# A change to a kernel

A Trainium2 kernel in raw Bass. Each change is traced through the code before it is run; then its result is given, and at the end why.

## The inputs

From the reference program:

~~~python
kernel_name = 'mk_decoder_preln_d1_seqx_r8_98e28b'
~~~

The reference program's inputs, by name, type and shape:

~~~text
x: float32 [64, 128, 128]
ctx_1024: float32 [64, 77, 128]
L0_attn_Wqkv: float32 [128, 384]
L0_attn_Wo: float32 [128, 128]
L0_attn_bo: float32 [128]
L0_xattn_Wq: float32 [128, 128]
L0_xattn_bq: float32 [128]
L0_xattn_Wk: float32 [128, 128]
L0_xattn_bk: float32 [128]
L0_xattn_Wv: float32 [128, 128]
L0_xattn_bv: float32 [128]
L0_xattn_Wo: float32 [128, 128]
L0_xattn_bo: float32 [128]
L0_xattn_w1: float32 [64, 3]
L0_xattn_b1: float32 [64]
L0_xattn_w2: float32 [64, 64]
L0_xattn_b2: float32 [64]
L0_xattn_w3: float32 [1, 64]
L0_xattn_b3: float32 [1]
L0_ffn_gate_w: float32 [8, 128]
L0_ffn_w_gate: float32 [512, 128]
L0_ffn_w_up: float32 [512, 128]
L0_ffn_w_down: float32 [128, 512]
L0_ffn_A1: float32 [8, 16, 128]
L0_ffn_B1: float32 [8, 512, 16]
L0_ffn_A3: float32 [8, 16, 128]
L0_ffn_B3: float32 [8, 512, 16]
L0_ffn_A2: float32 [8, 16, 512]
L0_ffn_B2: float32 [8, 128, 16]
~~~

## The kernel

This version passes the check below. Parts that the changes do not touch are left out, as marked.

~~~python
import math
import concourse.bass as bass
from concourse import mybir
from contextlib import ExitStack
F32 = mybir.dt.float32
F32R = mybir.dt.float32r
BF16 = mybir.dt.bfloat16
F16 = mybir.dt.float16
ACT = mybir.ActivationFunctionType
ALU = mybir.AluOpType
AX = mybir.AxisListType
B, T, C, H, DK = 64, 128, 128, 16, 8
QUADS, JH = 4, 4
TC = 77
EPS = 1e-5
LOG_T_MIN, LOG_T_MAX = math.log(0.1), math.log(10.0)
LIFT = 15 * 0.6931471805599453
def need(eng, sem, value):
    if isinstance(value, int) and value <= 0:
        return
    eng.wait_ge(sem, value)
# ... lines 22 to 25 left out
    identm=([128, 128], F32, "identm"), future=([128, T], F32, "future"))
CROSS_CONSTANTS = dict(
    ident=([128, 128], F32, "ident"), headmask=([128, JH], F32, "headmask"),
# ... lines 29 to 35 stand in the diff
             for name, (shape, dt, _) in constants.items()}
    return tiles, ctx.enter_context(nc.semaphore(tag + "_loaded"))
def load_constants(sp, tiles, loaded, constants, dram):
    for name, (shape, _, source) in constants.items():
# ... lines 40 to 45 stand in the diff
def row_stats(nc, X, ST, b):
    return nc.vector.bn_stats(ST[:, bass.ts(b, 6)], X[:, bass.ts(b, C)])
def inverse_std(nc, tag, X, ST, MEAN, RSTD, with_stats, load_more=None):
    ctx = ExitStack()
    with ctx:
# ... lines 51 to 59 left out
        if with_stats is not None:
            @block.sync
            def _(sp):
                for g in range(4):
                    sp.dma_start(X[:, g * 16 * C:(g + 1) * 16 * C].rearrange("t (b c) -> t b c", c=C),
                                 with_stats[g * 16:(g + 1) * 16].rearrange("b t c -> t b c")).then_inc(loaded[g], 16)
                load_more(sp)
# ... lines 67 to 71 left out
        def _(dve):
# ... lines 73 to 82 left out
            nc.vector.tensor_tensor(ve[:], m2_even, m2_odd, ALU.add).then_inc(step, 1)
# ... lines 84 to 86 left out
            nc.vector.tensor_scalar(ve[:], ve[:], 1.0 / C, EPS, ALU.mult, ALU.add).then_inc(step, 1)
            dve.wait_ge(step, 2)
            nc.vector.scalar_tensor_tensor(ve[:], t[:], 0.25, ve[:], ALU.mult, ALU.add).then_inc(step, 1)
            dve.wait_ge(rooted, 1)
            nc.vector.reciprocal(y[:], root[:]).then_inc(step, 1)
# ... lines 92 to 96 left out
            nc.vector.tensor_scalar(t[:], t[:], -0.5, 1.5, ALU.mult, ALU.add).then_inc(step, 1)
# ... lines 98 to 100 left out
def self_attention(nc, X, ST, MEAN, RSTD, constants, loaded):
    RING = 4
    ctx = ExitStack()
    with ctx:
        def sb(name, shape, dt=F32):
            return ctx.enter_context(nc.sbuf_tensor("sa_" + name, shape, dt))
        def ps(name, width):
            return ctx.enter_context(nc.psum_tensor("sa_" + name, [128, width], F32))
        def sem(name):
            return ctx.enter_context(nc.semaphore("sa_" + name))
        SQ, SK, M, O, R, L = ps("SQ", 1024), ps("SK", 1024), ps("M", 512), ps("O", 512), ps("R", 512), ps("L", 512)
# ... lines 112 to 116 left out
        shift = sb("shift", [128, 2, H, T], F32R)
# ... lines 118 to 121 left out
        qk = sb("qk", [128, 2 * C])
# ... lines 123 to 129 left out
        mT = sb("mT", [H, T], F32R)
# ... lines 131 to 135 left out
        const_set = sem("const_set")
# ... lines 137 to 164 left out
        def real(b):
            return not isinstance(b, int) or 0 <= b < B
# ... lines 167 to 176 left out
        SETS = 3
        SPLIT = 6
        @block.sync
        def _(sp):
            sp.wait_ge(const_set, SPLIT)
            def rows(b, p):
                sp.wait_ge(mT_sb, b + 1)
                need(sp, sk_ps, 2 * b - 2)
                sp.dma_start(shift[0:1, p].bitcast(F32), mT[:].bitcast(F32)).then_inc(m_row[p], 16)
# ... lines 186 to 191 left out
        def _(pool):
            nc.gpsimd.memset(VA[:], 0.0).then_inc(const_set, 1)
            pool.wait_ge(const_set, 1)
            nc.gpsimd.memset(VA[:, :, :, DK:DK + 1], 1.0).then_inc(const_set, 1)
            nc.gpsimd.memset(ones_row[:], 1.0).then_inc(const_set, 1)
# ... lines 197 to 214 left out
        def _(act):
            def xnT_copy(b):
                act.wait_ge(xnT_ps, b + 1)
                need(act, qkv_ps, b)
                nc.scalar.copy(xnT[:], M[:, 3 * C:4 * C]).then_inc(xnT_sb, 1)
            def v_copy(b, k):
                act.wait_ge(rope_part, 3 * (b + 1))
                need(act, pv_ps, 2 * b - 6)
                nc.scalar.copy(VA[:, k, :, 0:DK], M[:, 2 * C:3 * C].rearrange("k (h d) -> k h d", d=DK)).then_inc(v_sb, 1)
            def high(b, k):
                act.wait_ge(qkT_ps, b + 1)
                need(act, sk_ps, 2 * b - 6)
                nc.scalar.copy(HQK[:, k, :], M[:, 0:2 * T]).then_inc(h_ready, 1)
            def exps(b, h, k):
                act.wait_ge(sk_ps, 2 * b + h + 1)
                need(act, pv_ps, 2 * b + h - 3)
                nc.scalar.activation(P[:, 2 * (k % 2) + h, :], SK[:], ACT.Exp).then_inc(p_ready, 1)
# ... lines 232 to 235 left out
            def mT_copy(b, k, i):
# ... lines 237 to 239 left out
                nc.scalar.activation(mT[:], L[0:H, 0:T], ACT.Copy, scale=-1.0).then_inc(mT_sb, 1)
# ... lines 241 to 245 left out
            act.wait_ge(const_set, SETS)
            nc.scalar.copy(pick_row[:], identm[:]).then_inc(const_set, 1)
            for p in range(2):
                nc.scalar.copy(shift[:, p], future[:].unsqueeze(1).to_broadcast([128, H, T])).then_inc(const_set, 1)
# ... lines 250 to 268 left out
        def _(dve):
# ... lines 270 to 274 left out
            def rope(b):
# ... lines 276 to 279 left out
                nc.vector.tensor_tensor(rope_a[:], M[:, 0:2 * C], cos[:], ALU.mult).then_inc(rope_part, 1)
# ... lines 281 to 284 left out
                nc.vector.tensor_tensor(qk[:], rope_a[:], rope_b[:], ALU.add).then_inc(qk_roped, 1)
# ... lines 286 to 294 left out
            def norm(b):
                dve.wait_ge(oT_ps, b + 1)
                sums = R[:].rearrange("q (h e) -> q h e", e=32)
                nc.vector.reciprocal(rinv[:], sums[:, :, DK]).then_inc(o_rinv, 1)
# ... lines 299 to 303 left out
            def residual(b):
                dve.wait_ge(proj_ps, b + 1)
                xb = X[:, bass.ts(b, C)]
                nc.vector.tensor_tensor(xb, xb, L[:, T:T + C], ALU.add).then_inc(x_done, 1)
# ... lines 308 to 330 left out
        def _(pe):
# ... lines 332 to 334 left out
            def xn_transpose(b, p):
# ... lines 336 to 338 left out
                tr(M[:, 3 * C:4 * C], xn[:, p, :], ident[:]).then_inc(xnT_ps, 1)
            def qkv(b):
                pe.wait_ge(xnT_sb, b + 1)
                mm(M[:, 0:3 * C], xnT[:], wqkv[:], start=True, stop=True).then_inc(qkv_ps, 1)
            def qk_transpose(b):
# ... lines 344 to 346 left out
                tr(M[:, T:2 * T], qk[:, C:2 * C], ident[:]).then_inc(qkT_ps, 1)
# ... lines 348 to 408 left out
            def project(b):
                pe.wait_ge(onT_sb, b + 1)
                need(pe, x_done, b)
                pe.wait_ge(mT_sb, b + 4 if not isinstance(b, int) else min(b + 4, B))
                mm(L[:, T:T + C], ones_row[:], bo[:], start=True, stop=False)
                mm(L[:, T:T + C], onT[:], wo[:], start=False, stop=True).then_inc(proj_ps, 1)
            pe.wait_ge(loaded, ALL_LOADED)
            pe.wait_ge(const_set, SPLIT)
# ... lines 417 to 438 left out
def cross_attention(nc, X, ST, MEAN, RSTD, constants, loaded, dram):
    GROUP = 8
    SLOTS = 2 * GROUP
    ROUNDS = B // GROUP
    LAG = 11
    W = JH * TC
# ... lines 445 to 447 left out
    R8 = float(DK) ** 0.5
    ctx = ExitStack()
    with ctx:
        def sb(name, shape, dt=F32):
            return ctx.enter_context(nc.sbuf_tensor("xa_" + name, shape, dt))
        def ps(name, width):
            return ctx.enter_context(nc.psum_tensor("xa_" + name, [128, width], F32))
        def sem(name):
            return ctx.enter_context(nc.semaphore("xa_" + name))
# ... lines 457 to 466 stand in the diff
        heads = sb("heads", [128, H * TC], F32R)
        shift = sb("shift", [128, 2, JH, T], F32R)
        cx = sb("cx", [TC, 4, C])
        xn = sb("xn", [128, 2, C])
        xcT = sb("xcT", [C, T + TC])
        QK = sb("QK", [C, SLOTS, T + TC])
        HQ = sb("HQ", [C, QRING, T], F32R)
        LQ = sb("LQ", [C, QRING, T], F32R)
        HK = sb("HK", [C, SLOTS, T], F32R)
        LK = sb("LK", [C, SLOTS, T], F32R)
        VA = sb("VA", [128, VRING, 2, PART])
        KMH = sb("KMH", [C, 2, JH, TC], F32R)
        KML = sb("KML", [C, 2, JH, TC], F32R)
        qsum = sb("qsum", [C, SLOTS])
        ksum = sb("ksum", [C, SLOTS])
        mT = sb("mT", [128, SLOTS, T], F32R)
# ... lines 483 to 495 stand in the diff
        cfc = sb("cfc", [C, SLOTS])
        cfh = sb("cfh", [H, SLOTS])
# ... lines 498 to 504 left out
        rinv = sb("rinv", [128, H])
        on = sb("on", [128, C])
# ... lines 507 to 512 stand in the diff
        xn_ready = sem("xn_ready")
        xcT_ps = sem("xcT_ps")
# ... lines 515 to 517 left out
        k_sb = sem("k_sb")
# ... lines 519 to 526 left out
        mT_sb = sem("mT_sb")
        neg_ps = sem("neg_ps")
        e1_ready = sem("e1_ready")
# ... lines 530 to 540 stand in the diff
        qbl_ready = sem("qbl_ready")
        row_sb = sem("row_sb")
        m_row = [sem("m_row0"), sem("m_row1")]
# ... lines 544 to 551 left out
        onT_ps = sem("onT_ps")
        onT_sb = sem("onT_sb")
        proj_ps = sem("proj_ps")
# ... lines 555 to 562 stand in the diff
            r = (n - GROUP - 1) // GROUP
            return r if (n - GROUP - 1) % GROUP == 0 and 0 <= r < ROUNDS else None
        STEPS = range(-3, B + LAG + 3)
        def slot(b):
            return b % SLOTS
        def of_group(tile, r):
            p = r % 2
            return tile[:, p * GROUP * H:(p + 1) * GROUP * H]
        def columns(b):
            return slice(slot(b) * H, slot(b) * H + H)
        block = ctx.enter_context(nc.Block())
        @block.sync
        def _(sp):
            ctx_d = dram["ctx_1024"]
            def load(b):
                need(sp, xcT_ps, b - 3)
                sp.dma_start(cx[:, b % 4, :], ctx_d[b]).then_inc(cx_loaded[b % 4], 16)
            def rows(b):
                sp.wait_ge(row_sb, b + 1)
                need(sp, sk_ps, 2 * b - 2)
                for g in range(QUADS):
                    sp.dma_start(shift[32 * g:32 * g + 1, b % 2].bitcast(F32),
# ... lines 585 to 591 stand in the diff
                if real(n - LAG + 1):
                    rows(n - LAG + 1)
# ... lines 594 to 605 stand in the diff
            pool.wait_ge(loaded, ALL_LOADED)
            by_head = headmask[:].unsqueeze(2)
            def square(b):
# ... lines 609 to 615 stand in the diff
                                        ALU.subtract).then_inc(l_ready, 1)
                nc.gpsimd.tensor_tensor(LQ[:, q], QK[:, s, 0:T], HQ[:, q].bitcast(F32), ALU.subtract).then_inc(l_ready, 1)
            def key_masks(b):
                need(pool, sq_ps, b - 1)
                for part, (tile, keys) in enumerate(((KMH, HK), (KML, LK))):
                    if part == 1:
                        pool.wait_ge(l_ready, 2 * b + 1)
                    nc.gpsimd.tensor_tensor(tile[:, b % 2], keys[:, slot(b), 0:TC].unsqueeze(1).to_broadcast([C, JH, TC]),
                                            by_head.to_broadcast([C, JH, TC]), ALU.mult).then_inc(km_ready, 1)
            def query_masks(b):
                need(pool, sk_ps, 2 * b - 2)
                for tile, queries, ready in ((QMH, QBH, qbh_ready), (QML, QBL, qbl_ready)):
                    pool.wait_ge(ready, b + 1)
                    nc.gpsimd.tensor_tensor(tile[:, b % 2], queries[:, b % 2].unsqueeze(1).to_broadcast([C, JH, T]),
# ... lines 630 to 635 stand in the diff
                if real(n - LAG + 1):
                    query_masks(n - LAG + 1)
# ... lines 638 to 643 left out
        def _(act):
            def xcT_copy(b):
                act.wait_ge(xcT_ps, b + 1)
                need(act, qkv_ps, b)
                nc.scalar.copy(xcT[:], M[:, 512 - T - TC:512]).then_inc(xcT_sb, 1)
            def qkv_copy(b):
# ... lines 650 to 656 stand in the diff
                                     accum_out=ksum[:, s:s + 1]).then_inc(k_sb, 1)
                need(act, pv_ps, 2 * (b - VRING) + 2)
                v = M[0:TC, T + TC:2 * T + TC].rearrange("k (u e d) -> k e u d", e=2, d=DK)
                units = VA[0:TC, b % VRING, :, 0:32 * (H // 2)].rearrange("k e (u x) -> k e u x", x=32)
                nc.scalar.copy(units[:, :, :, 0:DK], v).then_inc(v_sb, 1)
            def mT_copy(b):
                act.wait_ge(mT_ps, b + 1)
                nc.scalar.activation(mT[0:H, slot(b)], O[0:H, 2 * T:3 * T], ACT.Copy, scale=-1.0).then_inc(mT_sb, 1)
            def exp_e(b):
                act.wait_ge(neg_ps, b + 1)
                need(act, z1_done, b - 1)
                need(act, e2_ready, b - 1)
                two = SQ[:, 0:1024].rearrange("q (n x) -> q n x", n=2)[:, :, 0:6 * TC]
                nc.scalar.activation(E1[:, b % 2, 0:12 * TC].rearrange("q (n x) -> q n x", n=2), two, ACT.Exp, scale=1.0 / R8)
                nc.scalar.activation(E1[:, b % 2, 12 * TC:16 * TC], SQ[:, 1024:1024 + 4 * TC], ACT.Exp,
                                     scale=1.0 / R8).then_inc(e1_ready, 1)
            def scaled(b):
                s = slot(b)
                act.wait_ge(cf_ready, 2 * (b // GROUP) + 2)
                need(act, qm_ready, 2 * b - 2)
                need(act, qbl_ready, b - 1)
                nc.scalar.activation(QBH[:, b % 2], QK[:, s, 0:T], ACT.Copy, scale=cfc[:, s:s + 1]).then_inc(qbh_ready, 1)
                if b > 0:
                    act.wait_ge(m_row[(b - 1) % 2], 64 * ((b - 1) // 2 + 1))
                nc.scalar.activation(row[:], mT[0:H, s].bitcast(F32), ACT.Copy, scale=cfh[:, s:s + 1]).then_inc(row_sb, 1)
# ... lines 682 to 687 stand in the diff
                need(act, oT_ps, b)
                nc.scalar.copy(o[:], O[:, 0:2 * T]).then_inc(o_sb, 1)
            def onT_copy(b):
                act.wait_ge(onT_ps, b + 1)
                need(act, proj_ps, b)
# ... lines 693 to 712 stand in the diff
                r = mlp_round(n)
                if real(n - LAG):
                    exps(n - LAG, 0)
                if mlp_round(n - 1) is not None and real(n + 1):
                    qkv_copy(n + 1)
                if r is not None:
                    gelu1(r)
                if real(n - LAG + 1):
                    scaled(n - LAG + 1)
                if real(n + 2) and r is None:
                    xcT_copy(n + 2)
                if real(n - LAG - 1):
                    o_copy(n - LAG - 1)
                if r is not None:
# ... lines 727 to 732 stand in the diff
                    exps(n - LAG, 1)
                if real(n - LAG - 1):
# ... lines 735 to 753 stand in the diff
                                        ALU.subtract, ALU.mult).then_inc(xn_ready, 1)
            def cast(b):
                dve.wait_ge(q_sb, b + 1)
                dve.wait_ge(k_sb, b + 1)
                need(dve, sk_ps, 2 * (b - SLOTS) + 2)
                nc.vector.tensor_copy(HK[:, slot(b), 0:TC], QK[:, slot(b), T:T + TC]).then_inc(h_ready, 1)
                need(dve, sq_ps, b - QRING + 1)
                nc.vector.tensor_copy(HQ[:, b % QRING], QK[:, slot(b), 0:T]).then_inc(h_ready, 1)
            def row_max(b):
                dve.wait_ge(sq_ps, b + 1)
                need(dve, mlp_ps, 3 * (b // GROUP - 2) + 1)
                m = FEAT[:, 1, columns(b)]
                two = SQ[:, 0:1024].rearrange("q (n x) -> q n x", n=2)[:, :, 0:6 * TC]
                nc.vector.tensor_reduce(m[:, 0:12].rearrange("q (n j) -> q n j", n=2),
                                        two.rearrange("q n (j k) -> q n j k", k=TC), AX.X, ALU.max).then_inc(max_ready, 1)
                nc.vector.tensor_reduce(m[:, 12:16], SQ[:, 1024:1024 + 4 * TC].rearrange("q (j k) -> q j k", k=TC), AX.X,
                                        ALU.max).then_inc(max_ready, 1)
            def sum_e(b):
                dve.wait_ge(e1_ready, b + 1)
                nc.vector.tensor_reduce(ZS[:, 0, columns(b)], E1[:, b % 2].rearrange("q (h k) -> q h k", k=TC), AX.X,
                                        ALU.add).then_inc(z1_done, 1)
            def sum_e2(b):
# ... lines 776 to 809 stand in the diff
                                               ALU.mult).then_inc(cf_step, 1)
                nc.vector.scalar_tensor_tensor(by_slot(cfd[:]), by_slot(CF[0:H]), 0.5,
                                               ident[0:H, 0:H].unsqueeze(1).to_broadcast([H, GROUP, H]), ALU.mult,
                                               ALU.mult).then_inc(cf_step, 1)
                dve.wait_ge(cf_step, 2 * r + 1)
                nc.vector.tensor_reduce(cfc[:, part], by_slot(cfs[:]), AX.X, ALU.add).then_inc(cf_ready, 1)
                dve.wait_ge(cf_step, 2 * r + 2)
                nc.vector.tensor_reduce(cfh[:, part], by_slot(cfd[:]), AX.X, ALU.add).then_inc(cf_ready, 1)
            def low(b):
                s = slot(b)
# ... lines 820 to 823 left out
            def norm(b):
# ... lines 825 to 828 left out
                nc.vector.reciprocal(r2, sums[:, :, :, DK]).then_inc(o_rinv, 1)
                dve.wait_ge(o_rinv, b + 1)
                need(dve, onT_ps, b)
                nc.vector.tensor_tensor(on[:].rearrange("q (u e d) -> q u e d", e=2, d=DK), sums[:, :, :, 0:DK],
                                        r2.unsqueeze(3).to_broadcast([128, H // 2, 2, DK]), ALU.mult).then_inc(o_norm, 1)
            def residual(b):
                dve.wait_ge(proj_ps, b + 1)
                xb = X[:, b * C:b * C + C]
                nc.vector.tensor_tensor(xb, xb, R[:, 3 * T:4 * T], ALU.add).then_inc(x_done, 1)
            def stats(b):
                dve.wait_ge(x_done, b + 1)
                nc.vector.bn_stats(ST[:, 6 * b:6 * b + 6], X[:, b * C:b * C + C]).then_inc(rows_done, 1)
            for n in STEPS:
# ... lines 842 to 862 stand in the diff
                    sum_e2(n - 1)
                if real(n + 3):
                    layernorm(n + 3)
                if r is not None:
# ... lines 867 to 869 left out
        def _(pe):
# ... lines 871 to 873 left out
            def xc_transpose(b, r):
                pe.wait_ge(xn_ready, b + 1)
# ... lines 876 to 882 stand in the diff
            def qkv(b):
                pe.wait_ge(xcT_sb, b + 1)
                mm(M[:, 0:T], wq[:], xcT[:, 0:T], start=True, stop=True)
                mm(M[:, T:T + TC], wk[:], xcT[:, T:T + TC], start=True, stop=True)
                mm(M[0:TC, T + TC:2 * T + TC], xcT[:, T:T + TC], wv[:], start=True, stop=True).then_inc(qkv_ps, 1)
            PARTS = ((HQ, KMH), (HQ, KML), (LQ, KMH))
            def scores(b, first_head, last_head, part, start, stop):
                g = first_head // JH
                rows = slice(32 * g, 32 * g + 32)
                queries, keys = PARTS[part]
                at = first_head // 6 * 512 + first_head % 6 * TC
                j = first_head % JH
                n = last_head - first_head
                return mm(SQ[:, at:at + n * TC], queries[rows, b % QRING],
                          keys[rows, b % 2, j:j + n].rearrange("c j k -> c (j k)"), start=start, stop=stop,
                          skip_group_check=True)
            def scores_outer(b):
# ... lines 900 to 903 left out
                for part in range(3):
# ... lines 905 to 914 left out
            def max_transpose(b):
                pe.wait_ge(max_ready, 2 * b + 2)
                need(pe, o_sb, min(b - LAG, B))
                tr(O[0:H, 2 * T:3 * T], FEAT[:, 1, columns(b)], ident[:]).then_inc(mT_ps, 1)
            def subtract_max(b):
                pe.wait_ge(mT_sb, b + 1)
                for a, n in enumerate((6, 6, 4)):
                    last = mm(SQ[:, 512 * a:512 * a + n * TC], mT[:, slot(b)], heads[:, 6 * a * TC:(6 * a + n) * TC],
                              start=False, stop=True, skip_group_check=True)
                last.then_inc(neg_ps, 1)
            def by_key(b, h):
# ... lines 926 to 929 left out
                quads = [(a, slice(32 * (2 * h + a), 32 * (2 * h + a) + 32), 32 * (2 * h + a)) for a in range(2)]
                for a, _, r in quads:
                    mm(bank(SK, a), pick[:, r // 32], shift[:, b % 2].rearrange("c j t -> c (j t)"),
                       start=True, stop=False)
                for part, (keys, queries) in enumerate(((HK, QMH), (HK, QML), (LK, QMH))):
                    for a, rows, _ in quads:
                        last = mm(bank(SK, a), keys[rows, slot(b)],
                                  queries[rows, b % 2].rearrange("c j t -> c (j t)"), start=False, stop=(part == 2))
# ... lines 938 to 943 stand in the diff
                    pe.wait_ge(mT_sb, min(b + LAG + 1, B))
                for e in range(2):
# ... lines 946 to 962 left out
            def project(b):
                pe.wait_ge(onT_sb, b + 1)
# ... lines 965 to 971 stand in the diff
                    last = mm(M[0:64, 0:128], w1s[:, f, :], of_group(FEAT[:, f], r), start=(f == 0), stop=(f == 2))
                last.then_inc(mlp_ps, 1)
            def mlp2(r):
                pe.wait_ge(mlp_act, 3 * r + 1)
                mm(M[:, 128:256], w2p[:], h1[:], start=True, stop=True).then_inc(mlp_ps, 1)
# ... lines 977 to 983 stand in the diff
            mm(R[0:1, 0:C], ones_row[:, 0:1], bo[:], start=False, stop=True).then_inc(bias_ps, 1)
            pe.wait_ge(prepared, PREPARED + 1)
            for n in STEPS:
                r = mlp_round(n)
                if real(n - LAG):
                    by_key(n - LAG, 0)
                if mlp_round(n - 1) is not None and real(n + 1):
                    qkv(n + 1)
                if real(n):
                    scores_outer(n)
                if r is not None:
# ... lines 995 to 1006 stand in the diff
                    qkv(n + 2)
                if real(n - LAG - 1):
                    o_transpose(n - LAG - 1)
                if real(n):
                    max_transpose(n)
                if r is not None:
                    mlp3(r)
                if real(n - LAG):
                    by_key(n - LAG, 1)
                if real(n):
                    subtract_max(n)
                if real(n + 2) and r is not None:
                    xc_transpose(n + 2, r)
                if real(n - LAG - 1):
                    on_transpose(n - LAG - 1)
                if real(n - LAG):
                    pv(n - LAG, 0)
FFN_WEIGHTS = dict(
    w1=([C, 512], "L0_ffn_w_gate", 1.0), w3=([C, 512], "L0_ffn_w_up", 1.0),
    b1=([C, 512], "L0_ffn_B1", 2.0), b3=([C, 512], "L0_ffn_B3", 2.0),
    a=([C, 256], "a13", 1.0), r=([C, 4, 256], "down_a2", 1.0), b2=([C, C], "L0_ffn_B2", 2.0))
# ... lines 1028 to 1033 left out
def load_ffn(sp, tiles, dram):
    raw, plain, loaded = tiles
    for n, (_, source, _) in FFN_WEIGHTS.items():
        sp.dma_start(raw[n][:], dram[source]).then_inc(loaded, 16)
    for n, (_, _, source) in FFN_CONSTANTS.items():
        sp.dma_start(plain[n][:], dram[source]).then_inc(loaded, 16)
def split_ffn(nc, outer, tiles):
# ... lines 1041 to 1044 left out
    with ctx:
# ... lines 1046 to 1049 left out
        def _(act):
            act.wait_ge(loaded, 16 * (len(FFN_WEIGHTS) + len(FFN_CONSTANTS)))
            for n, (_, _, scale) in FFN_WEIGHTS.items():
                nc.scalar.activation(hi[n][:], raw[n][:], ACT.Copy, scale=scale).then_inc(high, 1)
# ... lines 1054 to 1061 left out
def expert_ffn(nc, psum, X, MEAN, RSTD, hi, lo, plain, out_dram):
# ... lines 1063 to 1065 left out
    NT = NB * T
# ... lines 1067 to 1069 left out
    with ctx:
        def sb(name, shape, dt=F32):
            return ctx.enter_context(nc.sbuf_tensor("ff_" + name, shape, dt))
        def sem(name):
            return ctx.enter_context(nc.semaphore("ff_" + name))
# ... lines 1075 to 1082 left out
        M = sb("M", [128, 2, NT])
# ... lines 1084 to 1144 left out
        def real(g):
            return not isinstance(g, int) or 0 <= g < G
# ... lines 1147 to 1150 left out
        def _(sp):
            with sp.Fori(0, G) as g:
                sp.wait_ge(x_done, g + 1)
# ... lines 1154 to 1157 left out
            sp.wait_ge(stored, 16 * B)
        @block.gpsimd
        def _(pool):
            def slot_sum(g):
                pool.wait_ge(zt_done, NB * g + NB)
                need(pool, zT_ps, g)
                nc.gpsimd.tensor_tensor(zz[:], zt[:, :, 0, :], zt[:, :, 1, :], ALU.add).then_inc(zz_done, 1)
# ... lines 1165 to 1180 left out
        def _(act):
# ... lines 1182 to 1193 left out
            def masks(g):
                act.wait_ge(mask_ps, g + 1)
                need(act, z_done, 4 * g)
                nc.scalar.copy(M[:].rearrange("r s n -> r (s n)"), BF[:, 0:NT].bitcast(BF16)).then_inc(mask_sb, 1)
            def gate_odds(g):
                act.wait_ge(route, ROUTE * g + ROUTE)
                need(act, wt_ready, 2 * g)
                nc.scalar.activation(th[:], gap[:], ACT.Tanh, scale=0.5).then_inc(th_ready, 1)
# ... lines 1202 to 1244 left out
        def _(dve):
# ... lines 1246 to 1262 left out
            def ranks(g):
# ... lines 1264 to 1274 left out
                nc.vector.tensor_tensor(eq, eq, tri[:].rearrange("n e j -> n (e j)").unsqueeze(1)
                                        .to_broadcast([128, NB, E8 * E8]), ALU.mult).then_inc(route, 1)
                dve.wait_ge(route, at + 6)
                nc.vector.tensor_tensor(above[:], above[:], equal[:], ALU.add).then_inc(route, 1)
                dve.wait_ge(route, at + 7)
                nc.vector.tensor_reduce(rank[:], above[:], AX.X, ALU.add).then_inc(route, 1)
                dve.wait_ge(route, at + 8)
            def picks(g):
# ... lines 1283 to 1290 left out
                nc.vector.tensor_copy(ohx[:].rearrange("n s b e r -> n (s b e) r"),
                                      pick[:].rearrange("n s b e -> n (s b e)").unsqueeze(2)
                                      .to_broadcast([128, 2 * NB * E8, R])).then_inc(route, 1)
# ... lines 1294 to 1296 left out
                nc.vector.tensor_reduce(gap[:], ahead_by[:], AX.X, ALU.add).then_inc(route, 1)
                nc.vector.tensor_scalar(second[:], rank[:], 1.0, None, ALU.is_equal).then_inc(route, 1)
            def slot_weights(g, p):
                dve.wait_ge(th_ready, g + 1)
                nc.vector.tensor_scalar(wt[:, p, 0], th[:], -0.5, 0.5, ALU.mult, ALU.add).then_inc(wt_ready, 1)
                nc.vector.tensor_scalar(wt[:, p, 1], th[:], 0.5, 0.5, ALU.mult, ALU.add).then_inc(wt_ready, 1)
# ... lines 1303 to 1328 left out
            def residual_y(g, p):
                for s in range(2):
                    for n in range(NB):
                        xb = X[:, bass.ds((NB * g + n) * C, C)]
                        nc.vector.scalar_tensor_tensor(xb, Y[n][:, s * 2 * C:s * 2 * C + C], wt[:, p, s, n:n + 1], xb,
                                                       ALU.mult, ALU.add).then_inc(y_step, 1)
# ... lines 1335 to 1339 left out
            def residual_z(g):
                dve.wait_ge(extra_ps, g + 1)
                xg = X[:, bass.ds(g * (NB * C), NB * C)]
                nc.vector.tensor_tensor(xg, xg, BS[:, NT:NT + NB * C], ALU.add).then_inc(x_done, 1)
# ... lines 1344 to 1388 left out
        def _(pe):
# ... lines 1390 to 1421 left out
            def up(g, k, p):
# ... lines 1423 to 1425 left out
                cols = [slice((2 * u + c) * 128, (2 * u + c + 1) * 128) for c in range(2)]
# ... lines 1427 to 1529 left out
def kernel(**inputs):
# ... lines 1531 to 1547 left out
    for name, cols in (("L0_ffn_B1", 512), ("L0_ffn_B3", 512), ("L0_ffn_B2", C)):
# ... lines 1549 to 1558 left out
    scale = DK ** -0.5
# ... lines 1560 to 1562 left out
    arrays.update(
# ... lines 1564 to 1567 left out
        headsel=(np.arange(128)[:, None] // DK == np.arange(H)[None]).astype(np.float32),
# ... lines 1569 to 1577 left out
~~~

## The check

Each version is built for the chip and then run in the instruction-level simulator with its race detector on. The run must end, and the outputs must be finite and agree with the reference within bounds. A version can fail by a data race, a semaphore race, a deadlock, NaN or inf, wrong values, a read of memory that it has not written, or a refusal by the build. The simulator fills memory that was never written with NaN and refuses most reads of bytes that still belong to an earlier tile.

## Change 1, to the kernel above

~~~diff
--- before.py
+++ after.py
@@ -29,7 +29,8 @@
     headsel=([128, H], F32, "headsel"), wq=([C, C], F32, "L0_xattn_Wq"), wk=([C, C], F32, "L0_xattn_Wk"),
     wv=([C, C], F32, "L0_xattn_Wv"), wo=([C, C], F32, "L0_xattn_Wo"), bq=([C, 1], F32, "L0_xattn_bq"),
     bk=([C, 1], F32, "L0_xattn_bk"), bv=([C, 1], F32, "L0_xattn_bv"), bo=([1, C], F32, "L0_xattn_bo"),
-    w1b=([128, 3, 64], F32, "L0_xattn_w1"), b1=([64, 1], F32, "L0_xattn_b1"), b2=([64, 1], F32, "L0_xattn_b2"),
+    w1b=([128, 3, 64], F32, "L0_xattn_w1"),
+    w1c=([64, 1], F32, "L0_xattn_w1"), b1=([64, 1], F32, "L0_xattn_b1"), b2=([64, 1], F32, "L0_xattn_b2"),
     w2=([64, 64], F32, "L0_xattn_w2"), w3=([64, 1], F32, "L0_xattn_w3"), b3=([128, 1], F32, "L0_xattn_b3"))
 def constant_tiles(nc, ctx, tag, constants):
     tiles = {name: ctx.enter_context(nc.sbuf_tensor(f"{tag}_{name}", shape, dt))
@@ -40,6 +41,8 @@
         src = dram[source]
         if name == "w1b":
             src = src.unsqueeze(0).to_broadcast(shape)
+        if name == "w1c":
+            src = src[2:3].rearrange("a h -> h a")
         if name == "b3":
             src = src.to_broadcast(shape)
         sp.dma_start(tiles[name][:], src).then_inc(loaded, 16)
@@ -457,10 +460,12 @@
         SQ, SK, M, O, R = ps("SQ", 1536), ps("SK", 1024), ps("M", 512), ps("O", 512), ps("R", 512)
         ident, headmask, headsel, wq, wk, wv, wo, bq, bk, bv, bo = (
             constants[n] for n in ("ident", "headmask", "headsel", "wq", "wk", "wv", "wo", "bq", "bk", "bv", "bo"))
-        w1b, w2, w3, b1, b2, b3 = (constants[n] for n in ("w1b", "w2", "w3", "b1", "b2", "b3"))
+        w1b, w1c, w2, w3, b1, b2, b3 = (constants[n] for n in ("w1b", "w1c", "w2", "w3", "b1", "b2", "b3"))
         w1s = sb("w1s", [128, 3, 64])
         w2p = sb("w2p", [64, 128])
         w3r = sb("w3r", [64, 128])
+        b1s = sb("b1s", [64, 1])
+        nb3 = sb("nb3", [128, 1])
         ones_row = sb("ones_row", [1, T])
         bias = sb("bias", [1, C])
         pick = sb("pick", [128, QUADS, T], F32R)
@@ -483,13 +488,12 @@
         E1 = sb("E1", [128, 2, H * TC])
         E2 = sb("E2", [128, H * TC])
         ZS = sb("ZS", [128, 2, SLOTS * H])
-        zr = sb("zr", [128, GROUP * H])
-        zv = sb("zv", [128, GROUP * H])
+        zr = sb("zr", [128, 2, 2 * H])
+        zv = sb("zv", [128, 2 * H])
         qk = sb("qk", [C, GROUP])
         FEAT = sb("FEAT", [128, 3, SLOTS * H])
         h1 = sb("h1", [64, GROUP * H])
         h2 = sb("h2", [64, GROUP * H])
-        lt = sb("lt", [128, GROUP * H])
         CF = sb("CF", [128, GROUP * H])
         cfs = sb("cfs", [128, GROUP * H])
         cfd = sb("cfd", [H, GROUP * H])
@@ -507,6 +511,7 @@
         onT = sb("onT", [C, T])
         const_set = sem("const_set")
         act_set = sem("act_set")
+        pads = sem("pads")
         prepared = sem("prepared")
         bias_ps = sem("bias_ps")
         cx_loaded = [sem(f"cx_loaded{k}") for k in range(4)]
@@ -530,11 +535,14 @@
         e2_ready = sem("e2_ready")
         z1_done = sem("z1_done")
         z2_done = sem("z2_done")
-        z_step = sem("z_step")
-        group_ready = sem("group_ready")
+        zr_ready = sem("zr_ready")
+        qk_ready = sem("qk_ready")
+        sim_ready = sem("sim_ready")
+        zv_ready = sem("zv_ready")
+        var_ready = sem("var_ready")
         mlp_ps = sem("mlp_ps")
         mlp_act = sem("mlp_act")
-        clip_step = sem("clip_step")
+        clipped = sem("clipped")
         cf_step = sem("cf_step")
         cf_ready = sem("cf_ready")
         qbh_ready = sem("qbh_ready")
@@ -555,8 +563,9 @@
         x_done = sem("x_done")
         rows_done = sem("rows_done")
         ALL_LOADED = 16 * len(CROSS_CONSTANTS)
-        SETS = 8
-        PREPARED = 6
+        SETS = 4
+        PADS = 4
+        PREPARED = 8
         def real(b):
             return 0 <= b < B
         def mlp_round(n):
@@ -585,7 +594,7 @@
                                  row[JH * g:JH * g + JH].bitcast(F32)).then_inc(m_row[b % 2], 16)
             for b in range(4):
                 load(b)
-            sp.wait_ge(const_set, SETS)
+            sp.wait_ge(pads, PADS)
             for n in STEPS:
                 if n >= 0 and real(n + 4):
                     load(n + 4)
@@ -594,12 +603,8 @@
         @block.gpsimd
         def _(pool):
             nc.gpsimd.memset(ones_row[:], 1.0).then_inc(const_set, 1)
-            nc.gpsimd.memset(shift[:].bitcast(F32), 0.0).then_inc(const_set, 1)
-            nc.gpsimd.memset(HK[:].bitcast(F32), 0.0).then_inc(const_set, 1)
-            nc.gpsimd.memset(LK[:].bitcast(F32), 0.0).then_inc(const_set, 1)
-            nc.gpsimd.memset(mT[:].bitcast(F32), 0.0).then_inc(const_set, 1)
             nc.gpsimd.memset(VA[:], 0.0).then_inc(const_set, 1)
-            pool.wait_ge(const_set, 6)
+            pool.wait_ge(const_set, 2)
             units = VA[0:TC, :, :, 0:32 * (H // 2)].rearrange("k s e (u x) -> k (s e) u x", x=32)
             nc.gpsimd.memset(units[:, :, :, DK:DK + 1], 1.0).then_inc(const_set, 1)
             nc.gpsimd.memset(P[:], 0.0).then_inc(const_set, 1)
@@ -609,7 +614,25 @@
                 pool.wait_ge(e1_ready, b + 1)
                 need(pool, z2_done, b)
                 nc.gpsimd.tensor_tensor(E2[:], E1[:, b % 2], E1[:, b % 2], ALU.mult).then_inc(e2_ready, 1)
+            def similarity(r):
+                part = slice(r % 2 * GROUP, r % 2 * GROUP + GROUP)
+                pool.wait_ge(k_sb, GROUP * (r + 1))
+                need(pool, mlp_ps, 3 * (r - 2) + 1)
+                nc.gpsimd.tensor_tensor(qk[:], qsum[:, part], ksum[:, part], ALU.mult).then_inc(qk_ready, 1)
+                pool.wait_ge(qk_ready, r + 1)
+                nc.gpsimd.tensor_tensor(of_group(FEAT[:, 0], r).rearrange("c (s h) -> c s h", h=H),
+                                        headsel[:].unsqueeze(1).to_broadcast([C, GROUP, H]),
+                                        qk[:].unsqueeze(2).to_broadcast([C, GROUP, H]), ALU.mult).then_inc(sim_ready, 1)
+            def variance(i):
+                cols = slice(slot(2 * i) * H, slot(2 * i) * H + 2 * H)
+                need(pool, mlp_ps, 3 * (2 * i // GROUP - 2) + 1)
+                pool.wait_ge(zr_ready, i + 1)
+                pool.wait_ge(z2_done, 2 * i + 2)
+                nc.gpsimd.tensor_tensor(zv[:], ZS[:, 1, cols], zr[:, i % 2], ALU.mult).then_inc(zv_ready, 1)
+                pool.wait_ge(zv_ready, i + 1)
+                nc.gpsimd.tensor_tensor(FEAT[:, 2, cols], zv[:], zr[:, i % 2], ALU.mult).then_inc(var_ready, 1)
             def low(b):
+                need(pool, pads, PADS)
                 pool.wait_ge(h_ready, 2 * b + 2)
                 s, q = slot(b), b % QRING
                 nc.gpsimd.tensor_tensor(LK[:, s, 0:TC], QK[:, s, T:T + TC], HK[:, s, 0:TC].bitcast(F32),
@@ -630,6 +653,10 @@
                                             by_head.to_broadcast([C, JH, T]), ALU.mult).then_inc(qm_ready, 1)
             for n in STEPS:
                 late = mlp_round(n) is not None
+                if n % 2 == 1 and real(n - 2):
+                    variance((n - 3) // 2)
+                if mlp_round(n + 1) is not None:
+                    similarity(mlp_round(n + 1))
                 if mlp_round(n - 1) is not None and real(n + 1):
                     low(n + 1)
                     key_masks(n + 1)
@@ -650,7 +677,7 @@
                 s = slot(b)
                 act.wait_ge(qkv_ps, b + 1)
                 need(act, qbl_ready, b - SLOTS + 1)
-                need(act, group_ready, 2 * (b // GROUP) - 2)
+                need(act, sim_ready, b // GROUP - 1)
                 nc.scalar.activation(QK[:, s, 0:T], M[:, 0:T], ACT.Identity, bias=bq[:],
                                      accum_out=qsum[:, s:s + 1]).then_inc(q_sb, 1)
                 nc.scalar.activation(QK[:, s, T:T + TC], M[:, T:T + TC], ACT.Identity, bias=bk[:],
@@ -682,6 +709,8 @@
             def exps(b, h):
                 act.wait_ge(sk_ps, 2 * b + h + 1)
                 need(act, pv_ps, 2 * b + h - 3)
+                if b == 0 and h == 0:
+                    act.wait_ge(const_set, SETS)
                 nc.scalar.activation(P[0:TC, (2 * b + h) % 4, :], SK[0:TC, :], ACT.Exp).then_inc(p_ready, 1)
             def o_copy(b):
                 act.wait_ge(pv_ps, 2 * b + 2)
@@ -693,20 +722,22 @@
                 nc.scalar.copy(onT[:], R[:, 2 * T:3 * T]).then_inc(onT_sb, 1)
             def gelu1(r):
                 act.wait_ge(mlp_ps, 3 * r + 1)
-                nc.scalar.activation(h1[:], M[0:64, 0:128], ACT.Gelu, bias=b1[:]).then_inc(mlp_act, 1)
+                nc.scalar.activation(h1[:], M[0:64, 0:128], ACT.Gelu, bias=b1s[:]).then_inc(mlp_act, 1)
             def gelu2(r):
                 act.wait_ge(mlp_ps, 3 * r + 2)
                 nc.scalar.activation(h2[:], M[0:64, 128:256], ACT.Gelu, bias=b2[:]).then_inc(mlp_act, 1)
             def inverse_t(r):
-                act.wait_ge(clip_step, 2 * r + 2)
+                act.wait_ge(mlp_ps, 3 * r + 3)
                 need(act, cf_ready, 2 * r)
-                nc.scalar.activation(CF[:], lt[:], ACT.Exp, scale=-1.0).then_inc(mlp_act, 1)
+                nc.scalar.activation(CF[:], M[:, 256:384], ACT.Exp, bias=nb3[:], scale=-1.0).then_inc(mlp_act, 1)
             act.wait_ge(loaded, ALL_LOADED)
             rows4 = ident[:].rearrange("k (g r) -> k g r", r=32)[:, :, 0:1]
             nc.scalar.copy(pick[:], rows4.to_broadcast([128, QUADS, T])).then_inc(act_set, 1)
             nc.scalar.copy(heads[:].rearrange("h (g k) -> h g k", k=TC),
                            ident[:, 0:H].unsqueeze(2).to_broadcast([128, H, TC])).then_inc(act_set, 1)
-            act.wait_ge(const_set, SETS)
+            act.wait_ge(const_set, 3)
+            act.wait_ge(pads, PADS)
+            act.wait_ge(prepared, PREPARED)
             act.wait_ge(bias_ps, 1)
             nc.scalar.copy(bias[:], R[0:1, 0:C]).then_inc(prepared, 1)
             for n in STEPS:
@@ -727,6 +758,8 @@
                     gelu2(r)
                 if real(n):
                     mT_copy(n)
+                if r is not None:
+                    inverse_t(r)
                 if real(n + 2) and r is None:
                     qkv_copy(n + 2)
                 if real(n - LAG):
@@ -735,19 +768,24 @@
                     onT_copy(n - LAG - 1)
                 if real(n):
                     exp_e(n)
-                if r is not None:
-                    inverse_t(r)
-                    if real(n + 2):
-                        xcT_copy(n + 2)
+                if real(n + 2) and r is not None:
+                    xcT_copy(n + 2)
         @block.vector
         def _(dve):
             dve.wait_ge(loaded, ALL_LOADED)
-            dve.wait_ge(const_set, SETS)
-            for f, scale in enumerate((1.0 / (T * TC * R8), 1.0 / (T * R8), 1.0 / T)):
+            nc.vector.memset(HK[:].bitcast(F32), 0.0).then_inc(pads, 1)
+            nc.vector.memset(LK[:].bitcast(F32), 0.0).then_inc(pads, 1)
+            nc.vector.memset(mT[:].bitcast(F32), 0.0).then_inc(pads, 1)
+            nc.vector.memset(shift[:].bitcast(F32), 0.0).then_inc(pads, 1)
+            for f, scale in enumerate((1.0 / (T * TC * R8), 1.0 / (T * R8), 1.0 / (T * (TC - 1)))):
                 nc.vector.tensor_scalar(w1s[:, f, :], w1b[:, f, :], scale, None, ALU.mult).then_inc(prepared, 1)
             nc.vector.memset(w2p[:, 64:128], 0.0).then_inc(prepared, 1)
             nc.vector.tensor_copy(w2p[:, 0:64], w2[:]).then_inc(prepared, 1)
             nc.vector.tensor_copy(w3r[:], w3[:].to_broadcast([64, 128])).then_inc(prepared, 1)
+            nc.vector.scalar_tensor_tensor(b1s[:], w1c[:], -1.0 / (TC * (TC - 1)), b1[:], ALU.mult,
+                                           ALU.add).then_inc(prepared, 1)
+            nc.vector.tensor_scalar(nb3[:], b3[:], -1.0, None, ALU.mult).then_inc(prepared, 1)
+            dve.wait_ge(pads, PADS)
             def layernorm(b):
                 need(dve, xcT_ps, b - 1)
                 nc.vector.tensor_scalar(xn[:, b % 2, :], X[:, b * C:b * C + C], MEAN[:, b:b + 1], RSTD[:, b:b + 1],
@@ -776,34 +814,18 @@
                 dve.wait_ge(e2_ready, b + 1)
                 nc.vector.tensor_reduce(ZS[:, 1, columns(b)], E2[:].rearrange("q (h k) -> q h k", k=TC), AX.X,
                                         ALU.add).then_inc(z2_done, 1)
-            def features(r):
-                last = GROUP * (r + 1)
-                part = slice(r % 2 * GROUP, r % 2 * GROUP + GROUP)
-                dve.wait_ge(z1_done, last)
-                dve.wait_ge(k_sb, last)
-                nc.vector.reciprocal(zr[:], of_group(ZS[:, 0], r)).then_inc(z_step, 1)
-                nc.vector.tensor_tensor(qk[:], qsum[:, part], ksum[:, part], ALU.mult).then_inc(z_step, 1)
-                dve.wait_ge(z2_done, last)
-                dve.wait_ge(z_step, 4 * r + 1)
-                nc.vector.tensor_tensor(zv[:], of_group(ZS[:, 1], r), zr[:], ALU.mult).then_inc(z_step, 1)
-                dve.wait_ge(z_step, 4 * r + 2)
-                nc.vector.tensor_tensor(of_group(FEAT[:, 0], r).rearrange("c (s h) -> c s h", h=H),
-                                        headsel[:].unsqueeze(1).to_broadcast([C, GROUP, H]),
-                                        qk[:].unsqueeze(2).to_broadcast([C, GROUP, H]), ALU.mult).then_inc(group_ready, 1)
-                dve.wait_ge(z_step, 4 * r + 3)
-                nc.vector.tensor_tensor(zv[:], zv[:], zr[:], ALU.mult).then_inc(z_step, 1)
-                dve.wait_ge(z_step, 4 * r + 4)
-                nc.vector.tensor_scalar(of_group(FEAT[:, 2], r), zv[:], -1.0 / TC, 1.0 / (TC - 1), ALU.add,
-                                        ALU.mult).then_inc(group_ready, 1)
-            def clip(r):
-                dve.wait_ge(mlp_ps, 3 * r + 3)
-                nc.vector.tensor_scalar(lt[:], M[:, 256:384], b3[:], LOG_T_MIN, ALU.add, ALU.max).then_inc(clip_step, 1)
-                dve.wait_ge(clip_step, 2 * r + 1)
-                nc.vector.tensor_scalar(lt[:], lt[:], LOG_T_MAX, None, ALU.min).then_inc(clip_step, 1)
+            def inverse_sums(i):
+                cols = slice(slot(2 * i) * H, slot(2 * i) * H + 2 * H)
+                dve.wait_ge(z1_done, 2 * i + 2)
+                need(dve, var_ready, i - 1)
+                nc.vector.reciprocal(zr[:, i % 2], ZS[:, 0, cols]).then_inc(zr_ready, 1)
             def factors(r):
                 part = slice(r % 2 * GROUP, r % 2 * GROUP + GROUP)
                 dve.wait_ge(mlp_act, 3 * r + 3)
                 need(dve, row_sb, GROUP * (r - 1))
+                nc.vector.tensor_scalar(CF[:], CF[:], math.exp(-LOG_T_MAX), math.exp(-LOG_T_MIN), ALU.max,
+                                        ALU.min).then_inc(clipped, 1)
+                dve.wait_ge(clipped, r + 1)
                 by_slot = lambda t: t.rearrange("c (s h) -> c s h", h=H)
                 nc.vector.scalar_tensor_tensor(by_slot(cfs[:]), by_slot(CF[:]), 0.5,
                                                headsel[:].unsqueeze(1).to_broadcast([C, GROUP, H]), ALU.mult,
@@ -842,21 +864,20 @@
                 r = mlp_round(n)
                 if mlp_round(n - 1) is not None and real(n + 1):
                     cast(n + 1)
-                if r is not None:
-                    features(r)
+                if n % 2 == 1 and real(n - 2):
+                    inverse_sums((n - 3) // 2)
                 if real(n - 1):
                     sum_e(n - 1)
                 if real(n - LAG + 1):
                     low(n - LAG + 1)
+                if real(n - LAG - 2):
+                    residual(n - LAG - 2)
                 if real(n):
                     row_max(n)
                 if real(n - LAG - 2):
-                    residual(n - LAG - 2)
                     stats(n - LAG - 2)
                 if real(n - LAG - 1):
                     norm(n - LAG - 1)
-                if r is not None:
-                    clip(r)
                 if real(n + 2) and r is None:
                     cast(n + 2)
                 if real(n - 1):
@@ -876,7 +897,7 @@
                 pe.wait_ge(cx_loaded[b % 4], 16 * (b // 4 + 1))
                 need(pe, v_sb, b)
                 if r is not None:
-                    pe.wait_ge(clip_step, 2 * r + 1)
+                    pe.wait_ge(mlp_act, 3 * r + 3)
                 at = 512 - T - TC
                 tr(M[:, at:at + T], xn[:, b % 2, :], ident[:])
                 tr(M[:, at + T:512], cx[:, b % 4, :], ident[0:TC, 0:TC]).then_inc(xcT_ps, 1)
@@ -938,6 +959,8 @@
                 last.then_inc(sk_ps, 1)
             def pv(b, h):
                 pe.wait_ge(p_ready, 2 * b + h + 1)
+                if b == 0:
+                    pe.wait_ge(const_set, SETS)
                 if h == 0:
                     pe.wait_ge(v_sb, b + 1)
                     need(pe, o_sb, b)
@@ -965,7 +988,8 @@
                 mm(R[:, 3 * T:4 * T], ones_row[:], bias[:], start=True, stop=False)
                 mm(R[:, 3 * T:4 * T], onT[:], wo[:], start=False, stop=True).then_inc(proj_ps, 1)
             def mlp1(r, n):
-                pe.wait_ge(group_ready, 2 * r + 2)
+                pe.wait_ge(var_ready, GROUP * (r + 1) // 2)
+                pe.wait_ge(sim_ready, r + 1)
                 pe.wait_ge(max_ready, 2 * GROUP * (r + 1))
                 pe.wait_ge(v_sb, min(n + 2, B))
                 for f in range(3):
@@ -977,7 +1001,8 @@
             def mlp3(r):
                 pe.wait_ge(mlp_act, 3 * r + 2)
                 mm(M[:, 256:384], w3r[:], h2[:], start=True, stop=True).then_inc(mlp_ps, 1)
-            pe.wait_ge(const_set, SETS)
+            pe.wait_ge(const_set, 3)
+            pe.wait_ge(pads, PADS)
             pe.wait_ge(act_set, 2)
             pe.wait_ge(loaded, ALL_LOADED)
             mm(R[0:1, 0:C], bv[:], wo[:], start=True, stop=False)
@@ -995,12 +1020,12 @@
                     mlp1(r, n)
                 if real(n - LAG - 1):
                     pv(n - LAG - 1, 1)
+                if real(n - LAG - 2):
+                    project(n - LAG - 2)
                 if real(n + 2) and r is None:
                     xc_transpose(n + 2, None)
                 if real(n):
                     scores_inner(n)
-                if real(n - LAG - 2):
-                    project(n - LAG - 2)
                 if r is not None:
                     mlp2(r)
                 if real(n + 2) and r is None:
~~~

### Trace

1. The hunks in order.
 - Constants: new `w1c` [64,1], filled from row 2 of `L0_xattn_w1`.
 - Tiles: new `b1s` and `nb3`, smaller `zr` and `zv`, and `lt` gone.
 - Semaphores: `pads`, `zr_ready`, `qk_ready`, `sim_ready`, `zv_ready`, `var_ready` and `clipped` replace `z_step`, `group_ready` and `clip_step`. Counts become SETS=4, PADS=4, PREPARED=8.
 - SP waits on `pads`. Pool drops the memsets of HK, LK, mT and shift.
 - Pool gains `similarity` and `variance`. Its `low` waits on pads.
 - ACT: `qkv_copy` waits on `sim_ready`, the first `exps` waits on SETS, `inverse_t` reads PSUM M directly and moves up, and the start-up waits change.
 - DVE: pad memsets, `b1s`, `nb3`, `inverse_sums`, the clamp in `factors`, and `residual` before `row_max`.
 - PE: the waits of `xc_transpose`, `pv` and `mlp1` change, and `project` precedes `xc_transpose`/`scores_inner`.

2. Start-up counts. Pool: ones_row makes const_set 1, VA 2, then `pool.wait_ge(const_set, 2)`, units 3, P 4. ACT and PE wait for 3, which covers ones_row and both VA fills, so the V copy in `qkv_copy` follows the fills. Does anything touch P before its zeros? `exps(0,0)` waits for 4, and `pv(0,*)` waits for 4. Closed.

3. Pads. DVE increments `pads` four times. SP waits before `rows` writes shift. ACT waits before `mT_copy`. PE waits before any matmul. DVE itself waits before the first `cast` into HK. Pool's `low` waits by `need(pool, pads, PADS)` before writing LK, and `key_masks(n + 1)` follows `low(n + 1)` on Pool. All five engines that touch these tiles are ordered.

4. `prepared`: 3 (w1s) + 2 (w2p) + 1 (w3r) + b1s + nb3 = 8. ACT waits for 8, then adds the ninth with the bias copy. PE waits for 9. ACT waits on `bias_ps`, which PE produces after const_set, pads, act_set and loaded, so there is no ring. `b1s` and `nb3` are thus written before `gelu1` and `inverse_t`. `w1c` is counted by `16 * len(CROSS_CONSTANTS)`. Its source view has 64 single elements in one column, 64 partitions, matching the tile.

5. Arithmetic. Old third feature: (v - 1/77)/76, weight w/128, summed over 128 rows. New: v times w/(128*76), plus bias -w/(77*76). The constant summed over 128 rows with 1/128 gives exactly -w/(77*76), and `w1c` is row 2, the row for f=2. Equal. Temperature: exp(-clip(x+b3)) equals exp(-x-b3) clamped to [exp(-LOG_T_MAX), exp(-LOG_T_MIN)] = [0.1, 10]. ACT computes func(scale*in+bias), per the Trainium skill's ScalarE page, and bias is -b3. Equal; an overflow would need an argument near 88, which nothing shown suggests.

6. Does `variance` cover each group in time? It runs at odd n with real(n-2): n=3 gives i=0, n=9 gives i=3, n=17 gives i=7, n=65 gives i=31. `mlp1(0)` at n=9 waits var_ready 4; `mlp1(7)` at n=65 waits 32. Both counts are reached. Inputs at n=9: z1_done 8 comes from `sum_e(7)` in DVE step 8, z2_done 8 from `sum_e2(7)` in step 8. `inverse_sums(3)` opens DVE step 9, ahead of residual, so a PE wait in `mlp1` cannot hold it.

7. Reuse of these buffers. `zr[:, i % 2]`: `need(dve, var_ready, i - 1)` means variance(i-2) is finished. ZS[:,1] slot b is rewritten by `sum_e2(b+16)`; for b=0 that is step 17, after `inverse_sums(7)` waited var_ready 6, which covers i=0. FEAT[:,2]: for i=8, `3*(2-2)+1` = 1, so mlp1(0) has read it. `zv` is written, read and rewritten on Pool on the same partitions. The read-after-write has `zv_ready`, and the rewrite in variance(i+1) follows its wait on z2_done 2i+4, which `sum_e2(2i+3)` gives only after `square(2i+3)`, issued on Pool after variance(i).

8. `similarity(r)` runs at n=8, 16, ..., 64. k_sb 8 was reached by `qkv_copy(7)` at n=5; the query sum precedes it on ACT. Can `qkv_copy(16)` overwrite qsum slot 0? It waits `sim_ready` 1, provided at Pool step 8, while the copy is at step 14. FEAT[:,0] for r=2 waits mlp_ps 1. qk has `qk_ready` between its two operations. All operands are in SBUF, legal for Pool.

9. PSUM M. At r=0: mlp1 takes columns 0:128, mlp2 128:256, mlp3 256:384. `gelu1` needs 1, mlp2 needs mlp_act 1, `gelu2` needs 2, mlp3 needs mlp_act 2, `inverse_t` needs 3. Next, `xc_transpose` writes 307:512 of the same bank; it waits mlp_act 3r+3, given by `inverse_t`'s completion. ACT is the only reader of M here, so no bank collision remains. At n=65 no transpose follows.

10. CF. `inverse_t(r)` waits cf_ready 2r, after both `factors(r-1)` products read CF. `factors(r)` waits mlp_act 3r+3, clamps in place, then waits `clipped` r+1 before reading. The call of `factors` lies in unseen lines; its definition and counts agree with one call per round.

11. Could the moved `inverse_t` hang? ACT order: gelu1, scaled, o_copy, gelu2, mT_copy, inverse_t, exps h=1. PE order: mlp1, pv, project, scores_inner, mlp2, o_transpose, max_transpose, mlp3, by_key 1. Each ACT wait has its PE producer ahead of the next ACT-dependent PE wait. No cycle.

12. `project` and `residual`. Among accesses to bank R, project still falls between on_transpose(n-1 step) and o_transpose, since scores use SQ and xc_transpose uses M. DVE's residual(n-13) waits for project, which needs onT_sb from ACT's previous step; nothing before it on PE needs row_max(n), as mlp1 needs only max_ready through b=8r+7. The waits in `o_transpose` are unseen but their relative place has not changed.

13. Space shrinks: zr, zv and lt give back more than the three one-column tiles take.

14. Forecast: no fault found. The riskiest new access is PE's transpose into bank M right after ACT reads it, closed by `pe.wait_ge(mlp_act, 3 * r + 3)`. Next is the ZS reuse, closed through `need(dve, var_ready, i - 1)`. Remaining doubt lies in left-out Pool lines and the builder's view of the `w1c` column load.

Verdict before the run: it passes the check (chance of passing: 86 in 100).

### Result

The version produced NaN or inf.

~~~text
NonfiniteError: dt.float32@xa_M_set+256:[[512, 128], [1, 128]]_acted has 14208 nonfinite elements, 86.71875%
~~~

## Trying a fix

Step 5 found the spot and dismissed it. The message's `xa_M` at +256, 128 by 128, is `M[:, 256:384]`, which only `inverse_t` activates; the 14208 elements are 111 columns of 128 equal rows, since `w3r` repeats `w3`. Exp overflows there before `factors` can clamp. A bound is needed before Exp.

~~~diff
--- before.py
+++ after.py
@@ -544,4 +544,5 @@
         mlp_act = sem("mlp_act")
         clipped = sem("clipped")
+        floored = sem("floored")
         cf_step = sem("cf_step")
         cf_ready = sem("cf_ready")
@@ -730,5 +731,7 @@
                 act.wait_ge(mlp_ps, 3 * r + 3)
                 need(act, cf_ready, 2 * r)
-                nc.scalar.activation(CF[:], M[:, 256:384], ACT.Exp, bias=nb3[:], scale=-1.0).then_inc(mlp_act, 1)
+                nc.scalar.activation(CF[:], M[:, 256:384], ACT.Relu, bias=nb3[:]).then_inc(floored, 1)
+                act.wait_ge(floored, r + 1)
+                nc.scalar.activation(CF[:], CF[:], ACT.Exp, scale=-1.0).then_inc(mlp_act, 1)
             act.wait_ge(loaded, ALL_LOADED)
             rows4 = ident[:].rearrange("k (g r) -> k g r", r=32)[:, :, 0:1]
@@ -785,5 +788,5 @@
             nc.vector.scalar_tensor_tensor(b1s[:], w1c[:], -1.0 / (TC * (TC - 1)), b1[:], ALU.mult,
                                            ALU.add).then_inc(prepared, 1)
-            nc.vector.tensor_scalar(nb3[:], b3[:], -1.0, None, ALU.mult).then_inc(prepared, 1)
+            nc.vector.tensor_scalar(nb3[:], b3[:], -LOG_T_MIN, None, ALU.add).then_inc(prepared, 1)
             dve.wait_ge(pads, PADS)
             def layernorm(b):
@@ -824,6 +827,6 @@
                 dve.wait_ge(mlp_act, 3 * r + 3)
                 need(dve, row_sb, GROUP * (r - 1))
-                nc.vector.tensor_scalar(CF[:], CF[:], math.exp(-LOG_T_MAX), math.exp(-LOG_T_MIN), ALU.max,
-                                        ALU.min).then_inc(clipped, 1)
+                nc.vector.tensor_scalar(CF[:], CF[:], math.exp(-LOG_T_MIN), math.exp(-LOG_T_MAX), ALU.mult,
+                                        ALU.max).then_inc(clipped, 1)
                 dve.wait_ge(clipped, r + 1)
                 by_slot = lambda t: t.rearrange("c (s h) -> c s h", h=H)
~~~

Relu gives max(x + b3 - LOG_T_MIN, 0), so Exp of its negative lies in [0, 1]. Multiplying by 10 and taking the maximum with 0.1 gives the old clipped value. `floored` rises once a round and orders the rewrite of CF; `prepared`, `mlp_act` and tile space keep their totals. ACT gains no wait on another engine. One more semaphore, the Relu itself and a fault hidden behind the overflow are the remaining risks, all small. Chance of passing: 86 in 100.

The patched version passed the check.

The run confirms that bounding Exp's argument ends the nonfinite values and that the new scale and limit agree with the reference; it was not made on a chip. The patch cures the fault and keeps the change's direct ACT read of M. It gives up the single-instruction `inverse_t`: ACT adds a Relu and a wait on `floored`. `xc_transpose` still waits for Exp, though only Relu now reads M. No hunk was tested alone.

## Why change 1 failed

The rule comes from the check and the message: a nonfinite value on the way fails the run, even if a later line would bound it. Before the change the logit was clipped first, with `ALU.add, ALU.max` against `LOG_T_MIN` and then `ALU.min`, so Exp saw arguments between -2.30 and 2.30.

On a chip (not run) the failing version's `ALU.min` against `math.exp(-LOG_T_MIN)` should turn inf, or any huge saturated value, into 10, the intended result. Likely only the checker objects.

The trace in hindsight. Step 5 wrote "an overflow would need an argument near 88, which nothing shown suggests". Nothing printed bounded the logit either, so a missing hint was taken as a limit. The removed line `nc.vector.tensor_scalar(lt[:], M[:, 256:384], b3[:], LOG_T_MIN, ALU.add, ALU.max)` had kept `lt` at or above -2.30. The size of the logits is not printed, so the failure was a visible risk rather than a computable one. "Equal" in step 5 holds only for the value after the clamp, not for the intermediate. Step 14 repeated the omission by ranking bank M and ZS reuse as the riskiest accesses. The recounts of `prepared`, `pads` and `var_ready` and the constant folded into `b1s` stand, and the patched version leaves them as they were.

To carry over. When a change moves a clamp from before an Exp to after it, look for a printed bound on the Exp's raw argument; equality after the clamp does not keep the intermediate finite.
